# A change to a kernel

A Trainium2 kernel in raw Bass. Each change is traced through the code before it is run; then its result is given, and at the end why.

## The inputs

From the reference program:

~~~python
kernel_name = 'mk_dlrm_tower_d1_rec_r8_4334e6'
~~~

The reference program's inputs, by name, type and shape:

~~~text
dense_ctx: float32 [512, 16]
ids: int32 [512, 27]
tbl_0: float32 [125000, 128]
tbl_1: float32 [12500, 128]
tbl_2: float32 [12500, 128]
tbl_3: float32 [1250, 128]
tbl_4: float32 [12500, 128]
tbl_5: float32 [1000, 128]
tbl_6: float32 [12500, 128]
tbl_7: float32 [1250, 128]
tbl_8: float32 [1250, 128]
tbl_9: float32 [12500, 128]
tbl_10: float32 [1000, 128]
tbl_11: float32 [12500, 128]
tbl_12: float32 [1000, 128]
tbl_13: float32 [1250, 128]
tbl_14: float32 [12500, 128]
tbl_15: float32 [1250, 128]
tbl_16: float32 [1250, 128]
tbl_17: float32 [1250, 128]
tbl_18: float32 [1250, 128]
tbl_19: float32 [12500, 128]
tbl_20: float32 [1250, 128]
tbl_21: float32 [1250, 128]
tbl_22: float32 [1250, 128]
tbl_23: float32 [1000, 128]
tbl_24: float32 [1000, 128]
tbl_25: float32 [1000, 128]
tbl_26: float32 [1250, 128]
W_top1: float32 [367, 512]
b_top1: float32 [512]
W_top2: float32 [512, 256]
b_top2: float32 [256]
W_top3: float32 [256, 1]
~~~

## The kernel

This version passes the check below. Parts that the changes do not touch are left out, as marked.

~~~python
import concourse.bass as bass
from concourse import mybir
from contextlib import ExitStack
def dlrm_tower(nc, dense_rows, ids, picked_ids, gathered_tables, paired_tables, first_sizes, picked_tables,
               w1_chunks, b1_cols, w2, b2_cols, w3_cols, out):
    fp32 = mybir.dt.float32
    fp32r = mybir.dt.float32r
    i32 = mybir.dt.int32
    ALU = mybir.AluOpType
    ACT = mybir.ActivationFunctionType
    P = 128
    FG = len(gathered_tables) - LATE
    FP, B = picked_ids.shape
    F = FG + FP
    D = gathered_tables[0].shape[1]
    T = B // P
    S = 2
    G = P // S
    H = 4 // S
    R = P // H
    Q = S * H
    GH = G // H
    QUADS = []
    TILE_QUADS = []
# ... lines 25 to 29 left out
    PAIRS = len(pairs)
    HALF_QUADS = []
# ... lines 32 to 35 left out
    NQ = len(QUADS)
    def looked_up(k):
        return slice(P if k >= FP - LATE else 0, B)
    def how_many(k):
        return B - looked_up(k).start
    GB = 16 // S
    GU = 2 * GB
    U = GH // GU
    HP = P // U
    DN = dense_rows.shape[0]
    NC = len(CHUNKS)
    PAIR_ROWS = [sum(end - first for step, offset, first, end in chunk) for chunk in CHUNKS]
    DENSE_IN = 2
    DH = DN // DENSE_IN
    ROWS = [n + (DH if c < DENSE_IN else 0) for c, n in enumerate(PAIR_ROWS)]
    N1 = w2.shape[0] // P
    N2 = w2.shape[1] // P
    ORDER = [0, 2, 1, 3]
    V = P
    CH = [t.shape[0] // V for t in picked_tables]
    CM = max(CH)
    WARM_UP = 14
    BY_ACT = [2 if chunks == min(CH) and k > 0 else 3 for k, chunks in enumerate(CH)]
    HOT_SPLIT = 3
    TABLES = 3
    RING = 10
    DUE = [1, 2, 3, 4, 5, 6, 7, 8, 9]
    PROGRESS_AT = [0, 0, 0, 0, 1, 2, 3, 4, 5, 7, 8, 9, 10, 12, 13, 14,
# ... lines 64 to 66 left out
    DURING_PICKS = len(DUE)
    BY_CHUNK = (T - 1,)
    L1_SIGNALS = [0, 2, 4, 6]
    POOL_LAST_READS = [(0, 1, 2), (2,)]
    ctx = ExitStack()
    with ctx:
        def sb(name, shape, dt=fp32):
            return ctx.enter_context(nc.sbuf_tensor(name, shape, dt))
        def pb(name, shape, dt=fp32):
            return ctx.enter_context(nc.psum_tensor(name, shape, dt))
        def sem(name):
            return ctx.enter_context(nc.semaphore(name))
# ... lines 79 to 82 left out
        table = sb("table", [V, TABLES, CM, D])
        parts = sb("parts", [V, 2, 2, CM, D], fp32r)
        hot = sb("hot", [V, 2, CM, B], fp32r)
        ident = sb("ident", [P, P])
        rows = sb("rows", [P, RING, 4, D])
        ET = sb("ET", [P, T, G, F, S])
        gram = sb("gram", [P, 2, S, F, GH])
        zT = sb("zT", [P, T, NC, P])
        w1_sb = sb("w1_sb", [P, NC, N1 * P])
        w2_sb = sb("w2_sb", [P, N1, N2 * P])
        w3_sb = sb("w3_sb", [P, N2])
        b1_sb = sb("b1_sb", [P, N1])
        b2_sb = sb("b2_sb", [P, N2])
        h1 = sb("h1", [P, N1, P])
        h2 = sb("h2", [P, N2, P])
        y_sb = table[0:1, 0, 0:B // D, :].rearrange("o a d -> o (a d)")
        psT = pb("psT", [P, 2, 4, P])
        psG = pb("psG", [P, 2, 2, 512])
        psH = pb("psH", [P, 2, 4, P])
        def h1_psum(t, n):
            if t == 0:
                return psG[:, 1, n // 2, P * (n % 2):P * (n % 2 + 1)]
            return psG[:, n // 2, n % 2, 0:P] if t == T - 1 else psH[:, n // 2, n % 2, :]
        def h2_psum(t, n):
            return psH[:, n, 2, :] if t == T - 1 else psH[:, 0, 2 + n, :]
        def y_psum(t):
            return psH[0:1, 0 if t == T - 1 else 1, 3, :]
        def picked_psum(k):
            if k < FP - LATE:
                return psG[:, k % 2, 0, :]
            if k % 2 == 0:
                return psH[:, 0, 0:T - 1, :].rearrange("p t s -> p (t s)")
            return psG[:, 0, 0, 0:B - P]
        psN = psH[:, 1, 0, 0:2 * CM].rearrange("p (x c) -> p x c", x=2)
        last_gram = gram[:, (T - 1) % 2, :, :, :].rearrange("p s j g -> p (s j g)").rearrange(
            "p (u s j g) -> p u s j g", u=U, s=S, j=F)
        grams = nc.dram_tensor("pair_grams", (T - 1, S, G, F * GH), fp32, kind="Internal").ap()
        last_grams = nc.dram_tensor("last_pair_grams", (U, S, G, F * GU), fp32, kind="Internal").ap()
# ... lines 121 to 126 left out
        small_in = sem("small_in")
# ... lines 128 to 141 left out
        progress = sem("progress")
# ... lines 143 to 149 left out
        last_gram_out = [sem(f"last_gram_out_{u}") for u in range(U)]
        chunk_in = [[sem(f"chunk_in_{t}_{c}") for c in range(NC)] for t in range(T - 1)]
        last_chunk_in = [[sem(f"last_chunk_in_{u}_{c}") for c in range(NC)] for u in range(U)]
        pairs_ready = sem("pairs_ready")
        l1_done = sem("l1_done")
        l2_done = sem("l2_done")
        l3_done = sem("l3_done")
        h1_dve = sem("h1_dve")
        h1_act = sem("h1_act")
        h2_dve = sem("h2_dve")
        h2_act = sem("h2_act")
        y_ready = sem("y_ready")
        out_done = sem("out_done")
        def write_gram(eng, t, s):
            eng.dma_start(grams[t, s, :, :], gram[s:P:S, t % 2, s, :, :].rearrange("q j g -> q (j g)")
                          ).then_inc(gram_out[t], 16)
        def wait_written(eng, t):
            eng.wait_ge(gram_out[t], 16 * S)
        def read_pairs(eng, t, c):
            r = 0
            for step, offset, first, end in CHUNKS[c]:
                n = end - first
                src = grams[t, :, :, :].rearrange("s (h i) x -> (s h) (i x)", h=H)
                src = src[:, 0:step * GH * end].rearrange("q (m k g) -> k m q g", k=step, g=GH)
                eng.dma_start(zT[r:r + n, t, c, :].rearrange("r (q g) -> r q g", q=Q),
                              src[offset, first:end, :, :]).then_inc(chunk_in[t][c], 16)
                r += n
        def write_last_gram(eng, u, s):
            eng.dma_start(last_grams[u, s, :, :], last_gram[s:P:S, u, s, :, :].rearrange("q j g -> q (j g)")
                          ).then_inc(last_gram_out[u], 16)
        def wait_last_written(eng, u):
            eng.wait_ge(last_gram_out[u], 16 * S)
        def read_last_pairs(eng, u, c):
            r = 0
            for step, offset, first, end in CHUNKS[c]:
                n = end - first
                src = last_grams[u, :, :, :].rearrange("s (h i) x -> (s h) (i x)", h=H)
                src = src[:, 0:step * GU * end].rearrange("q (m k g) -> k m q g", k=step, g=GU)
                eng.dma_start(zT[r:r + n, T - 1, c, HP * u:HP * (u + 1)].rearrange("r (q g) -> r q g", q=Q),
                              src[offset, first:end, :, :]).then_inc(last_chunk_in[u][c], 16)
                r += n
        def row_number(k, c):
            return row_no[:, int(CH[k] != min(CH)), c:c + 1]
        BY_DVE = [n >= DURING_PICKS and n % 2 == 0 for n in range(NQ)]
        COPIES = [len({len(item) for item in items}) for t, items in QUADS]
        def wait_copied(eng, n):
            by_dve = sum(COPIES[x] for x in range(n) if BY_DVE[x])
            by_act = sum(COPIES[:n]) - by_dve
            if by_dve:
                eng.wait_ge(et_dve, by_dve)
            if by_act:
                eng.wait_ge(et_act, by_act)
# ... lines 202 to 214 left out
        def unit_views(m, bank):
            t, u = divmod(m, U)
            if t == T - 1:
                place = last_gram[:, u, :, :, GB * bank:GB * (bank + 1)]
            else:
                place = gram[:, t % 2, :, :, GU * u + GB * bank:GU * u + GB * (bank + 1)]
            return (place.rearrange("p s j g -> p g j s"),
                    psG[:, m % 2, bank, 0:GB * S * F].rearrange("p (g j s) -> p g j s", j=F, s=S))
        def units(t):
            return [("unit", U * t + u) for u in range(U)]
        def quads(a, b):
            return [("quad", n) for n in range(a, b)]
        def mlp(t):
            return [("layer1", t), ("layer2", t), ("layer2_end", t)]
        steps = units(0) + [("write", 0), ("pairs", 0), ("ready", FP - 1), ("pick", FP - 2)] + quads(9, 10) + [("pick", FP - 1), ("layer1", 0)]
        steps += quads(10, 12) + units(1) + [("write", 1)] + quads(12, 13) + [("layer2", 0), ("layer2_end", 0)] + quads(13, 15)
        steps += [("unit", 2 * U), ("layer3", 0), ("unit", 2 * U + 1), ("write", 2), ("unit", U * (T - 1)), ("write_last", 0)]
        steps += [("layer1", 1)] + quads(15, 16) + [("layer2", 1), ("layer2_end", 1)]
        steps += quads(16, 17) + [("layer3", 1), ("unit", U * T - 1), ("write_last", 1)]
        steps += mlp(2) + [("read_last", 1), ("layer3", T - 2), ("half", 0), ("half", 1),
                           ("relu1", T - 1), ("layer2", T - 1), ("layer3", T - 1)]
        block = ctx.enter_context(nc.Block())
        @block.sync
        def _(sp):
            sp.dma_start(ids_sb[:, :], ids).then_inc(ids_in, 16)
            for k in range(FP):
                if k >= TABLES:
                    sp.wait_ge(hot_ready, 2 * (k - TABLES + 1))
                    sp.wait_ge(last_hot_ready, k - TABLES + 1)
                if k > 0:
                    sp.dma_start(pick_ids[:, k % TABLES, :], picked_ids[k].partition_broadcast(V)
                                 ).then_inc(pick_ids_in[k], 16)
                if k >= TABLES:
                    sp.wait_ge(low_ready, 2 * (k - TABLES + 1))
                sp.dma_start(table[:, k % TABLES, 0:CH[k], :],
                             picked_tables[k].rearrange("(p c) d -> p c d", c=CH[k])).then_inc(table_in[k], 16)
                if k == FP - 3:
                    sp.dma_start(w1_sb[:, :, :], w1_chunks).then_inc(w1_in, 16)
                if k == TABLES - 1:
                    for c in range(DENSE_IN):
                        sp.dma_start(zT[PAIR_ROWS[c]:ROWS[c], :, c, :],
                                     dense_rows[DH * c:DH * (c + 1), :].rearrange("k (t p) -> k t p", p=P)).then_inc(dense_in, 16)
                    sp.dma_start(b1_sb[:, :], b1_cols).then_inc(small_in, 16)
                    sp.dma_start(b2_sb[:, :], b2_cols).then_inc(small_in, 16)
                    sp.dma_start(w3_sb[:, :], w3_cols).then_inc(small_in, 16)
            for t in range(T - 1):
                sp.wait_ge(gram_dve, U * (t + 1))
                sp.wait_ge(gram_act, U * (t + 1))
                write_gram(sp, t, 0)
                wait_written(sp, t)
                for c in range(NC):
                    read_pairs(sp, t, c)
                if t == 0:
                    sp.dma_start(w2_sb[:, :, :], w2.rearrange("(k p) n -> p k n", p=P)).then_inc(w2_in, 16)
            sp.wait_ge(gram_dve, U * T)
            sp.wait_ge(gram_act, U * T)
            write_last_gram(sp, U - 1, 0)
            wait_last_written(sp, U - 1)
            read_last_pairs(sp, U - 1, 0)
            sp.wait_ge(y_ready, T)
            sp.dma_start(out.rearrange("b o -> o b"), y_sb[:, :]).then_inc(out_done, 16)
            sp.wait_ge(out_done, 16)
        @block.gpsimd
        def _(pool):
            pool.memset(ident[:, :], 0.0).then_inc(ident_zero, 1)
            pool.wait_ge(ident_zero, 1)
            pool.affine_select(out=ident[:, :], in_=ident[:, :], compare_op=ALU.not_equal, fill=1.0, base=0,
                               pattern=[[-1, P]], channel_multiplier=1).then_inc(ident_ready, 1)
            for x, chunks in enumerate((min(CH), max(CH))):
                pool.iota(row_int[:, x, :], pattern=[[1, CM]], base=0, channel_multiplier=chunks
                          ).then_inc(row_int_ready, 1)
            pool.wait_ge(row_int_ready, 2)
            pool.wait_ge(ids_in, 16)
            number = 0
            for n in range(NQ):
                if n >= RING:
                    pool.wait_ge(filled, n - RING + 1)
                for x, item in enumerate(QUADS[n][1]):
                    if PROGRESS_AT[number] > 0:
                        pool.wait_ge(progress, PROGRESS_AT[number])
                    if len(item) == 1:
                        pool.indirect_dma_start(
                            out=rows[:, n % RING, x, :], out_offset=None, in_=gathered_tables[item[0]],
                            in_offset=bass.IndirectOffsetOnAxis(ap=ids_sb[:, number:number + 1], axis=0),
                        ).then_inc(gathered[n], 16)
                    else:
                        if number == T * FG + LATE - U * PAIRS:
                            pool.wait_ge(pairs_ready, len(set(first_sizes)))
                        pool.indirect_dma_start(
                            out=rows[:, n % RING, x, :], out_offset=None, in_=paired_tables[pairs.index(item)],
                            in_offset=bass.IndirectOffsetOnAxis(ap=ids_sb[:, number:number + 1], axis=0),
                        ).then_inc(gathered[n], 16)
                    number += 1
            for u in range(U):
                wait_last_written(pool, u)
                for c in POOL_LAST_READS[u]:
                    read_last_pairs(pool, u, c)
        @block.tensor
        def _(pe):
            def transposes(n):
                items = QUADS[n][1]
                pe.wait_ge(gathered[n], 16 * len(items))
                if n >= 2:
                    wait_copied(pe, n - 1)
                for x in range(len(items)):
                    last = pe.transpose(psT[:, n % 2, x, :], rows[:, n % RING, x, :], ident[:, :])
                last.then_inc(filled, 1)
            def pick(k):
                if k == FP - LATE + 1:
# ... lines 324 to 326 left out
                for x, ready in enumerate((high_ready, low_ready)):
# ... lines 328 to 331 left out
                    for c in range(CH[k]):
                        if x == 1 and c in (0, CH[k] // 2):
                            pe.wait_ge(ready, 2 * k + (1 if c == 0 else 2))
                        if k == 0 and x == 0 and c == CH[k] // 2:
                            pe.wait_ge(high_ready, 1)
                        if x == 0:
                            if c in (0, HOT_SPLIT):
                                pe.wait_ge(hot_ready, 2 * k + (1 if c == 0 else 2))
                            elif c == CH[k] - BY_ACT[k]:
                                pe.wait_ge(last_hot_ready, k + 1)
                        last = pe.matmul(picked_psum(k), parts[:, k % 2, x, c, :], hot[:, k % 2, c, looked_up(k)],
                                         start=x == 0 and c == 0, stop=x == 1 and c == CH[k] - 1)
                        if c == CH[k] // 2 - 1 or c == CH[k] - 1 - x:
                            last.then_inc(progress, 1)
                last.then_inc(picked, 1)
            def product_unit(m):
                t, u = divmod(m, U)
# ... lines 349 to 357 left out
                if m == 2 * U - 1:
                    pe.wait_ge(h1_dve, 2)
                    pe.wait_ge(h1_act, 2)
                for bank in range(2):
                    if m >= 2:
                        pe.wait_ge(gram_act if bank else gram_dve, m - 1)
                    for x in range(GB):
                        for h in range(H):
# ... lines 366 to 369 left out
                            if x == GB - 1:
                                last.then_inc(multiplied[h], 1)
                            if x == GB // 2 - 1 and h == H - 1:
                                last.then_inc(progress, 1)
            def layer1(t):
                if t == 0:
                    pe.wait_ge(w1_in, 16)
                    pe.wait_ge(dense_in, 16 * DENSE_IN)
                    pe.wait_ge(gram_dve, U)
                    pe.wait_ge(gram_act, U)
                for c in range(NC):
                    pe.wait_ge(chunk_in[t][c], 16 * len(CHUNKS[c]))
                if t > 0:
                    pe.wait_ge(y_ready, t)
                for n in range(N1):
                    for c in range(NC):
                        last = pe.matmul(h1_psum(t, n), w1_sb[0:ROWS[c], c, P * n:P * (n + 1)],
                                         zT[0:ROWS[c], t, c, :], start=c == 0, stop=c == NC - 1)
                        if c == 0:
                            last.then_inc(progress, 1)
                    if n % 2 == 1:
                        last.then_inc(l1_done, 1)
            def layer1_half(u):
                columns = slice(HP * u, HP * (u + 1))
                for c in range(NC):
                    pe.wait_ge(last_chunk_in[u][c], 16 * len(CHUNKS[c]))
                    for n in ORDER if c == NC - 1 else range(N1):
                        if u == 0 and c == 0:
                            pe.wait_ge(gram_act if n % 2 else gram_dve, U * T - 1 + n // 2)
                        last = pe.matmul(h1_psum(T - 1, n)[:, columns], w1_sb[0:ROWS[c], c, P * n:P * (n + 1)],
                                         zT[0:ROWS[c], T - 1, c, columns], start=c == 0, stop=c == NC - 1)
                        if u == U - 1 and c == NC - 1:
                            last.then_inc(l1_done, 1)
            def layer2(t, outputs):
                if t == 0:
                    pe.wait_ge(w2_in, 16)
                if t not in BY_CHUNK:
                    pe.wait_ge(h1_dve, 2 * (t + 1))
                    order = [(k, n) for n in outputs for k in range(N1)]
                else:
                    order = [(k, n) for n in outputs for k in ORDER]
                first, end = order[0][0], order[-1][0]
                for k, n in order:
                    if n == 0:
                        pe.wait_ge(h1_dve if k < 2 else h1_act, 2 * t + 1 + k % 2)
                    last = pe.matmul(h2_psum(t, n), w2_sb[:, k, P * n:P * (n + 1)], h1[:, k, :],
                                     start=k == first, stop=k == end)
                    if k == end:
                        last.then_inc(l2_done, 1)
                    elif k == first:
                        last.then_inc(progress, 1)
            def layer3(t):
                if t == 0:
                    pe.wait_ge(small_in, 48)
                elif t < T - 1:
                    pe.wait_ge(y_ready, t)
                for k in range(N2):
                    if k == 1 and t == T - 1:
                        pe.wait_ge(h2_act, 1)
                    else:
                        pe.wait_ge(h2_dve, N2 * t + k + 1)
                    last = pe.matmul(y_psum(t), w3_sb[:, k:k + 1], h2[:, k, :], start=k == 0, stop=k == N2 - 1)
                last.then_inc(l3_done, 1)
            pe.wait_ge(ident_ready, 1)
            for x in range(WARM_UP):
                pe.matmul(psH[:, 0, 0, :], ident[:, :], ident[:, :], start=True, stop=True)
            for x in range(FP - LATE):
                pick(x)
                for n in range(DURING_PICKS):
                    if DUE[n] == x:
                        transposes(n)
            for step, x in steps:
                if step == "pick":
                    pick(x)
                elif step == "unit":
                    product_unit(x)
                elif step == "quad":
                    transposes(x)
                elif step == "layer1":
                    layer1(x)
                elif step == "layer2":
                    layer2(x, range(1 if x < T - 1 else N2))
                elif step == "layer2_end":
                    layer2(x, range(1, N2))
                elif step == "layer3":
                    layer3(x)
                elif step == "half":
                    layer1_half(x)
        @block.vector
        def _(dve):
            def quad_copy(n):
                if BY_DVE[n]:
                    dve.wait_ge(filled, n + 1)
                    for to, of in quad_views(n):
                        dve.tensor_copy(to, of).then_inc(et_dve, 1)
            def make_hot(k):
                dve.wait_ge(pick_ids_in[k], 16)
                if k >= 2:
                    dve.wait_ge(picked, k - 1)
                own = CH[k] - BY_ACT[k]
                for first, end in ((0, HOT_SPLIT), (HOT_SPLIT, own)):
                    shape = [V, end - first, how_many(k)]
                    numbers = psN[:, int(CH[k] != min(CH)), first:end]
                    dve.tensor_tensor(hot[:, k % 2, first:end, looked_up(k)], pick_ids[:, k % TABLES, looked_up(k)].unsqueeze(1).to_broadcast(shape),
                                      numbers.unsqueeze(2).to_broadcast(shape), ALU.is_equal).then_inc(hot_ready, 1)
            def split_low(k):
                dve.wait_ge(high_ready, k + 1)
                half = CH[k] // 2
                for first, end in ((0, half), (half, CH[k])):
                    dve.tensor_tensor(parts[:, k % 2, 1, first:end, :], table[:, k % TABLES, first:end, :],
                                      parts[:, k % 2, 0, first:end, :], ALU.subtract).then_inc(low_ready, 1)
            def unit_copies(m):
                if m // U >= 2:
                    wait_written(dve, m // U - 2)
                for h in range(H):
                    dve.wait_ge(multiplied[h], 2 * m + 1)
                dve.tensor_copy(*unit_views(m, 0)).then_inc(gram_dve, 1)
            def relu1(t):
                for n in range(2):
                    dve.wait_ge(l1_done, L1_SIGNALS[t] + 1 + (2 * n if t in BY_CHUNK else 0))
                    dve.tensor_scalar(h1[:, n, :], h1_psum(t, n), b1_sb[:, n:n + 1], 0.0, ALU.add, ALU.max
                                      ).then_inc(h1_dve, 1)
            def relu2(t):
                if t < T - 1:
                    dve.wait_ge(l2_done, N2 * (t + 1))
                else:
                    dve.wait_ge(l2_done, N2 * t + 1)
                for n in range(N2 if t < T - 1 else 1):
                    dve.tensor_scalar(h2[:, n, :], h2_psum(t, n), b2_sb[:, n:n + 1], 0.0, ALU.add, ALU.max
                                      ).then_inc(h2_dve, 1)
            def take_y(t):
                dve.wait_ge(l3_done, t + 1)
                to, of = y_sb[:, P * t:P * (t + 1)], y_psum(t)
                if t == T - 1:
                    to = to.rearrange("o (s u x) -> o u s x", s=S, u=U)
                    of = of.rearrange("o (u s x) -> o u s x", s=S, u=U)
                dve.tensor_copy(to, of).then_inc(y_ready, 1)
            def second_ids():
                dve.wait_ge(ids_in, 16)
                first = T * FG + LATE - U * PAIRS
                ids_of_pairs = ids_sb[P // 2:P, first:first + U * PAIRS].rearrange("p (u x) -> p u x", u=U)
                for size in sorted(set(first_sizes)):
                    x = [y for y in range(PAIRS) if first_sizes[y] == size]
                    part = ids_of_pairs[:, :, x[0]:x[-1] + 1]
                    dve.tensor_scalar(part, part, size, None, ALU.add).then_inc(pairs_ready, 1)
            dve.memset(psG[:, :, 1, :], 0.0).then_inc(banks_zero, 1)
            dve.wait_ge(row_no_ready, 2)
            for k in range(FP - LATE + 1):
                make_hot(k)
                split_low(k)
            dve.wait_ge(small_in, 48)
            for step, x in steps:
                if step == "ready":
                    make_hot(x)
                    split_low(x)
                elif step == "pairs":
                    second_ids()
                elif step == "unit":
                    unit_copies(x)
                elif step == "quad":
                    quad_copy(x)
                elif step in ("layer1", "relu1"):
                    relu1(x)
                elif step == "layer2_end" or step == "layer2" and x == T - 1:
                    relu2(x)
                elif step == "layer3":
                    take_y(x)
        @block.scalar
        def _(act):
            def quad_copy(n):
                if not BY_DVE[n]:
                    act.wait_ge(filled, n + 1)
                    for to, of in quad_views(n):
                        act.copy(to, of).then_inc(et_act, 1)
            def pick_copy(k):
                act.wait_ge(picked, k + 1)
                tiles = how_many(k) // P
                act.copy(ET[:, T - tiles:T, :, F - 1 - k, :], picked_psum(k).rearrange("d (t s g) -> d t g s", t=tiles, s=S)
                         ).then_inc(picked_out, 1)
            def split_high(k):
                act.wait_ge(table_in[k], 16)
                if k >= 2:
                    act.wait_ge(picked, k - 1)
                half = CH[k] // 2
                if k == 0:
                    act.copy(parts[:, k % 2, 0, 0:half, :], table[:, k % TABLES, 0:half, :]).then_inc(first_half_ready, 1)
                    act.copy(parts[:, k % 2, 0, half:CH[k], :], table[:, k % TABLES, half:CH[k], :]).then_inc(high_ready, 1)
                else:
                    act.copy(parts[:, k % 2, 0, 0:CH[k], :], table[:, k % TABLES, 0:CH[k], :]).then_inc(high_ready, 1)
            def make_last_hot(k, first=0, end=None):
                act.wait_ge(pick_ids_in[k], 16)
                for c in range(CH[k] - BY_ACT[k], CH[k])[first:end]:
                    act.activation(hot[:, k % 2, c, looked_up(k)], pick_ids[:, k % TABLES, looked_up(k)], ACT.Abs, bias=row_number(k, c),
                                   scale=-1.0).then_inc(distance_ready, 1)
            def finish_last_hot(k):
                act.wait_ge(distance_ready, sum(BY_ACT[:k + 1]))
                last = hot[:, k % 2, CH[k] - BY_ACT[k]:CH[k], looked_up(k)]
                act.activation(last, last, ACT.Relu, bias=1.0, scale=-1.0).then_inc(last_hot_ready, 1)
            def unit_copies(m):
                if m // U >= 2:
                    wait_written(act, m // U - 2)
                for h in range(H):
                    act.wait_ge(multiplied[h], 2 * m + 2)
                act.copy(*unit_views(m, 1)).then_inc(gram_act, 1)
            def write_half(t):
                act.wait_ge(gram_dve, U * (t + 1))
                act.wait_ge(gram_act, U * (t + 1))
                write_gram(act, t, 1)
            def write_last_half(u):
                act.wait_ge(gram_dve, U * (T - 1) + u + 1)
                act.wait_ge(gram_act, U * (T - 1) + u + 1)
                if u < U - 1:
                    write_last_gram(act, u, 0)
                write_last_gram(act, u, 1)
            def read_last_half(u):
                wait_last_written(act, u)
                read_last_pairs(act, u, 1)
            def relu1(t):
                for n in range(2, 4):
                    act.wait_ge(l1_done, L1_SIGNALS[t] + 2 + (2 * (n - 2) if t in BY_CHUNK else 0))
                    act.activation(h1[:, n, :], h1_psum(t, n), ACT.Relu, bias=b1_sb[:, n:n + 1]).then_inc(h1_act, 1)
            def last_relu2():
                act.wait_ge(l2_done, N2 * T)
                act.activation(h2[:, 1, :], h2_psum(T - 1, 1), ACT.Relu, bias=b2_sb[:, 1:2]).then_inc(h2_act, 1)
            act.dma_start(pick_ids[:, 0, :], picked_ids[0].partition_broadcast(V)).then_inc(pick_ids_in[0], 16)
            act.wait_ge(row_int_ready, 2)
            act.copy(row_no[:, :, :], row_int[:, :, :]).then_inc(row_no_ready, 1)
            act.copy(psN, row_int[:, :, :]).then_inc(row_no_ready, 1)
            act.wait_ge(row_no_ready, 2)
            make_last_hot(0, 0, 2)
# ... lines 600 to 608 left out
                if x + 1 == FP - LATE:
                    finish_last_hot(x + 1)
                for n in range(DURING_PICKS):
                    if DUE[n] == x:
                        quad_copy(n)
            split_high(FP - LATE + 1)
            act.wait_ge(small_in, 48)
            for step, x in steps:
                if step == "ready":
                    if x > FP - LATE + 1:
                        split_high(x)
                    make_last_hot(x)
                    finish_last_hot(x)
                elif step == "pick":
                    pick_copy(x)
                elif step == "unit":
                    unit_copies(x)
                elif step == "quad":
                    quad_copy(x)
                elif step == "write":
                    write_half(x)
                elif step == "write_last":
                    write_last_half(x)
                elif step == "read_last":
                    read_last_half(x)
                elif step in ("layer1", "relu1"):
                    relu1(x)
                elif step == "layer2" and x == T - 1:
                    last_relu2()
def feature_order(sizes, picked):
    by_size = sorted(range(len(sizes)), key=lambda f: (-sizes[f], f))
    gather, pick = by_size[:-picked], by_size[-picked:]
    return gather, pick[::-1]
def chunk_rows(features, n_dense):
    n = len(features)
    def pair(i, j):
        a, b = sorted((features[i], features[j]))
        return a * n - a * (a + 1) // 2 + b - a - 1
    chunks = [[pair(*divmod(step * m + offset, n)) for step, offset, first, end in chunk for m in range(first, end)]
              for chunk in CHUNKS]
    for c in range(2):
        chunks[c] += [n * (n - 1) // 2 + x for x in range(n_dense // 2 * c, n_dense // 2 * (c + 1))]
    return [c + [-1] * (128 - len(c)) for c in chunks]
PICKED = 12
LATE = 2
CHUNKS = [[(7, 1, 0, 104), (28, 7, 0, 13)], [(7, 2, 0, 104), (28, 7, 13, 26)], [(7, 3, 0, 104), (28, 14, 0, 13)]]
def kernel(**inputs):
    import numpy as np
    import concourse.bacc as bacc
    from concourse.bass_utils import run_bass_kernel_spmd
    def columns(v):
        return np.ascontiguousarray(np.asarray(v).reshape(-1, 128).T)
    ids = np.asarray(inputs["ids"])
# ... lines 662 to 664 left out
    w1_chunks = np.zeros((128, len(CHUNKS), w1.shape[1]), w1.dtype)
# ... lines 666 to 670 left out
    last = len(ids) - 128
# ... lines 672 to 676 left out
    arrays = {
        "in_dense": np.ascontiguousarray(np.concatenate([dense[:, :last], dense_last], 1)),
        "in_ids": np.ascontiguousarray(np.concatenate(
            [ids[:128, gathered]] + [ids[b:b + 128, gather] for b in range(128, last, 128)]
            + [ids[last:, gather[:1]]] + paired_ids, 1)),
        "in_picked_ids": np.ascontiguousarray(ids[:, pick].T),
        "in_w1": w1_chunks,
        "in_b1": columns(inputs["b_top1"]),
        "in_w2": np.ascontiguousarray(inputs["W_top2"]),
        "in_b2": columns(inputs["b_top2"]),
        "in_w3": columns(inputs["W_top3"]),
    }
    for f in gather + pick:
        table = np.asarray(inputs[f"tbl_{f}"])
        if f in pick:
            table = np.concatenate([table, np.zeros((-len(table) % 128, table.shape[1]), table.dtype)])
        arrays[f"in_tbl_{f}"] = np.ascontiguousarray(table)
    for a, b in pairs:
        arrays[f"in_tbl_{a}_{b}"] = np.concatenate([np.asarray(inputs[f"tbl_{a}"]), np.asarray(inputs[f"tbl_{b}"])])
    nc = bacc.Bacc("TRN2", target_bir_lowering=False, num_devices=1)
    aps = {name: nc.dram_tensor(name, a.shape, mybir.dt.from_np(a.dtype), kind="ExternalInput").ap()
           for name, a in arrays.items()}
    out = nc.dram_tensor("out_y", (ids.shape[0], 1), mybir.dt.float32, kind="ExternalOutput").ap()
    dlrm_tower(nc, aps["in_dense"], aps["in_ids"], aps["in_picked_ids"],
               [aps[f"in_tbl_{f}"] for f in gathered], [aps[f"in_tbl_{a}_{b}"] for a, b in pairs],
               [inputs[f"tbl_{a}"].shape[0] for a, b in pairs], [aps[f"in_tbl_{f}"] for f in pick],
               aps["in_w1"], aps["in_b1"], aps["in_w2"], aps["in_b2"], aps["in_w3"], out)
    r = run_bass_kernel_spmd(nc, [arrays], core_ids=[0])
    return r.results[0]["out_y"]
~~~

## The check

Each version is built for the chip and then run in the instruction-level simulator with its race detector on. The run must end, and the outputs must be finite and agree with the reference within bounds. A version can fail by a data race, a semaphore race, a deadlock, NaN or inf, wrong values, a read of memory that it has not written, or a refusal by the build. The simulator fills memory that was never written with NaN and refuses most reads of bytes that still belong to an earlier tile.

## Change 1, to the kernel above

~~~diff
--- before.py
+++ after.py
@@ -2,7 +2,7 @@
 from concourse import mybir
 from contextlib import ExitStack
 def dlrm_tower(nc, dense_rows, ids, picked_ids, gathered_tables, paired_tables, first_sizes, picked_tables,
-               w1_chunks, b1_cols, w2, b2_cols, w3_cols, out):
+               w1_chunks, b1_cols, w2, b2_cols, b2_row, w3_cols, w3_row, out):
     fp32 = mybir.dt.float32
     fp32r = mybir.dt.float32r
     i32 = mybir.dt.int32
@@ -95,7 +95,12 @@
         b2_sb = sb("b2_sb", [P, N2])
         h1 = sb("h1", [P, N1, P])
         h2 = sb("h2", [P, N2, P])
-        y_sb = table[0:1, 0, 0:B // D, :].rearrange("o a d -> o (a d)")
+        b2_rows = sb("b2_rows", [P, N2 * P])
+        w3_rows = sb("w3_rows", [P, N2 * P])
+        h2_rows = sb("h2_rows", [P, N2 * P])
+        y_cols = sb("y_cols", [P, T - 1])
+        y_rows = sb("y_rows", [T - 1, P])
+        y_sb = table[0:1, 0, 0, 0:P]
         psT = pb("psT", [P, 2, 4, P])
         psG = pb("psG", [P, 2, 2, 512])
         psH = pb("psH", [P, 2, 4, P])
@@ -103,10 +108,11 @@
             if t == 0:
                 return psG[:, 1, n // 2, P * (n % 2):P * (n % 2 + 1)]
             return psG[:, n // 2, n % 2, 0:P] if t == T - 1 else psH[:, n // 2, n % 2, :]
-        def h2_psum(t, n):
-            return psH[:, n, 2, :] if t == T - 1 else psH[:, 0, 2 + n, :]
-        def y_psum(t):
-            return psH[0:1, 0 if t == T - 1 else 1, 3, :]
+        h2_rows_psum = psH[:, 0, 2:4, :].rearrange("p n s -> p (n s)")
+        def last_h2_psum(n):
+            return psH[:, n, 2, :]
+        y_psum = psH[0:1, 0, 3, :]
+        y_rows_psum = psT[0:T - 1, 0, 0, :]
         def picked_psum(k):
             if k < FP - LATE:
                 return psG[:, k % 2, 0, :]
@@ -156,6 +162,10 @@
         l3_done = sem("l3_done")
         h1_dve = sem("h1_dve")
         h1_act = sem("h1_act")
+        rows_added = sem("rows_added")
+        y_cols_ready = sem("y_cols_ready")
+        y_turned = sem("y_turned")
+        y_rows_ready = sem("y_rows_ready")
         h2_dve = sem("h2_dve")
         h2_act = sem("h2_act")
         y_ready = sem("y_ready")
@@ -224,15 +234,11 @@
             return [("unit", U * t + u) for u in range(U)]
         def quads(a, b):
             return [("quad", n) for n in range(a, b)]
-        def mlp(t):
-            return [("layer1", t), ("layer2", t), ("layer2_end", t)]
         steps = units(0) + [("write", 0), ("pairs", 0), ("ready", FP - 1), ("pick", FP - 2)] + quads(9, 10) + [("pick", FP - 1), ("layer1", 0)]
-        steps += quads(10, 12) + units(1) + [("write", 1)] + quads(12, 13) + [("layer2", 0), ("layer2_end", 0)] + quads(13, 15)
-        steps += [("unit", 2 * U), ("layer3", 0), ("unit", 2 * U + 1), ("write", 2), ("unit", U * (T - 1)), ("write_last", 0)]
-        steps += [("layer1", 1)] + quads(15, 16) + [("layer2", 1), ("layer2_end", 1)]
-        steps += quads(16, 17) + [("layer3", 1), ("unit", U * T - 1), ("write_last", 1)]
-        steps += mlp(2) + [("read_last", 1), ("layer3", T - 2), ("half", 0), ("half", 1),
-                           ("relu1", T - 1), ("layer2", T - 1), ("layer3", T - 1)]
+        steps += quads(10, 12) + units(1) + [("write", 1)] + quads(12, 13) + [("layer2", 0)] + quads(13, 15)
+        steps += units(2) + [("write", 2), ("unit", U * (T - 1)), ("write_last", 0)]
+        steps += [("layer1", 1)] + quads(15, 16) + [("layer2", 1)] + quads(16, 17) + [("unit", U * T - 1), ("write_last", 1)]
+        steps += [("layer1", 2), ("layer2", 2), ("read_last", 1), ("turn", 0), ("last_layer1", T - 1), ("last_layer2", 0), ("last_layer3", 0)]
         block = ctx.enter_context(nc.Block())
         @block.sync
         def _(sp):
@@ -257,6 +263,8 @@
                     sp.dma_start(b1_sb[:, :], b1_cols).then_inc(small_in, 16)
                     sp.dma_start(b2_sb[:, :], b2_cols).then_inc(small_in, 16)
                     sp.dma_start(w3_sb[:, :], w3_cols).then_inc(small_in, 16)
+                    sp.dma_start(b2_rows[:, :], b2_row.partition_broadcast(P)).then_inc(small_in, 16)
+                    sp.dma_start(w3_rows[:, :], w3_row.partition_broadcast(P)).then_inc(small_in, 16)
             for t in range(T - 1):
                 sp.wait_ge(gram_dve, U * (t + 1))
                 sp.wait_ge(gram_act, U * (t + 1))
@@ -271,9 +279,11 @@
             write_last_gram(sp, U - 1, 0)
             wait_last_written(sp, U - 1)
             read_last_pairs(sp, U - 1, 0)
-            sp.wait_ge(y_ready, T)
-            sp.dma_start(out.rearrange("b o -> o b"), y_sb[:, :]).then_inc(out_done, 16)
-            sp.wait_ge(out_done, 16)
+            sp.wait_ge(y_rows_ready, 1)
+            sp.dma_start(out[0:B - P, :].rearrange("(t p) o -> t (p o)", p=P), y_rows[:, :]).then_inc(out_done, 16)
+            sp.wait_ge(y_ready, 1)
+            sp.dma_start(out[B - P:B, :].rearrange("p o -> o p"), y_sb).then_inc(out_done, 16)
+            sp.wait_ge(out_done, 32)
         @block.gpsimd
         def _(pool):
             pool.memset(ident[:, :], 0.0).then_inc(ident_zero, 1)
@@ -379,8 +389,6 @@
                     pe.wait_ge(gram_act, U)
                 for c in range(NC):
                     pe.wait_ge(chunk_in[t][c], 16 * len(CHUNKS[c]))
-                if t > 0:
-                    pe.wait_ge(y_ready, t)
                 for n in range(N1):
                     for c in range(NC):
                         last = pe.matmul(h1_psum(t, n), w1_sb[0:ROWS[c], c, P * n:P * (n + 1)],
@@ -389,47 +397,46 @@
                             last.then_inc(progress, 1)
                     if n % 2 == 1:
                         last.then_inc(l1_done, 1)
-            def layer1_half(u):
-                columns = slice(HP * u, HP * (u + 1))
+            def last_layer1():
                 for c in range(NC):
-                    pe.wait_ge(last_chunk_in[u][c], 16 * len(CHUNKS[c]))
+                    for u in range(U):
+                        pe.wait_ge(last_chunk_in[u][c], 16 * len(CHUNKS[c]))
                     for n in ORDER if c == NC - 1 else range(N1):
-                        if u == 0 and c == 0:
+                        if c == 0:
                             pe.wait_ge(gram_act if n % 2 else gram_dve, U * T - 1 + n // 2)
-                        last = pe.matmul(h1_psum(T - 1, n)[:, columns], w1_sb[0:ROWS[c], c, P * n:P * (n + 1)],
-                                         zT[0:ROWS[c], T - 1, c, columns], start=c == 0, stop=c == NC - 1)
-                        if u == U - 1 and c == NC - 1:
+                        last = pe.matmul(h1_psum(T - 1, n), w1_sb[0:ROWS[c], c, P * n:P * (n + 1)],
+                                         zT[0:ROWS[c], T - 1, c, :], start=c == 0, stop=c == NC - 1)
+                        if c == NC - 1:
                             last.then_inc(l1_done, 1)
-            def layer2(t, outputs):
+            def layer2_rows(t):
                 if t == 0:
                     pe.wait_ge(w2_in, 16)
-                if t not in BY_CHUNK:
-                    pe.wait_ge(h1_dve, 2 * (t + 1))
-                    order = [(k, n) for n in outputs for k in range(N1)]
                 else:
-                    order = [(k, n) for n in outputs for k in ORDER]
-                first, end = order[0][0], order[-1][0]
-                for k, n in order:
-                    if n == 0:
-                        pe.wait_ge(h1_dve if k < 2 else h1_act, 2 * t + 1 + k % 2)
-                    last = pe.matmul(h2_psum(t, n), w2_sb[:, k, P * n:P * (n + 1)], h1[:, k, :],
-                                     start=k == first, stop=k == end)
-                    if k == end:
+                    pe.wait_ge(rows_added, t)
+                for k in range(N1):
+                    pe.wait_ge(h1_dve if k < 2 else h1_act, 2 * t + 1 + k % 2)
+                    last = pe.matmul(h2_rows_psum, h1[:, k, :], w2_sb[:, k, :], start=k == 0, stop=k == N1 - 1)
+                    if k == N1 - 1:
                         last.then_inc(l2_done, 1)
-                    elif k == first:
+                    elif k != 1:
                         last.then_inc(progress, 1)
-            def layer3(t):
-                if t == 0:
-                    pe.wait_ge(small_in, 48)
-                elif t < T - 1:
-                    pe.wait_ge(y_ready, t)
+            def last_layer2():
+                pe.wait_ge(rows_added, T - 1)
+                for n in range(N2):
+                    for k in ORDER:
+                        if n == 0:
+                            pe.wait_ge(h1_dve if k < 2 else h1_act, 2 * (T - 1) + 1 + k % 2)
+                        last = pe.matmul(last_h2_psum(n), w2_sb[:, k, P * n:P * (n + 1)], h1[:, k, :],
+                                         start=k == ORDER[0], stop=k == ORDER[-1])
+                    last.then_inc(l2_done, 1)
+            def last_layer3():
                 for k in range(N2):
-                    if k == 1 and t == T - 1:
-                        pe.wait_ge(h2_act, 1)
-                    else:
-                        pe.wait_ge(h2_dve, N2 * t + k + 1)
-                    last = pe.matmul(y_psum(t), w3_sb[:, k:k + 1], h2[:, k, :], start=k == 0, stop=k == N2 - 1)
+                    pe.wait_ge(h2_act if k else h2_dve, 1)
+                    last = pe.matmul(y_psum, w3_sb[:, k:k + 1], h2[:, k, :], start=k == 0, stop=k == N2 - 1)
                 last.then_inc(l3_done, 1)
+            def turn_y():
+                pe.wait_ge(y_cols_ready, T - 1)
+                pe.transpose(y_rows_psum, y_cols[:, :], ident[:, :]).then_inc(y_turned, 1)
             pe.wait_ge(ident_ready, 1)
             for x in range(WARM_UP):
                 pe.matmul(psH[:, 0, 0, :], ident[:, :], ident[:, :], start=True, stop=True)
@@ -448,13 +455,16 @@
                 elif step == "layer1":
                     layer1(x)
                 elif step == "layer2":
-                    layer2(x, range(1 if x < T - 1 else N2))
-                elif step == "layer2_end":
-                    layer2(x, range(1, N2))
-                elif step == "layer3":
-                    layer3(x)
-                elif step == "half":
-                    layer1_half(x)
+                    layer2_rows(x)
+                elif step == "turn":
+                    turn_y()
+                elif step == "last_layer1":
+                    last_layer1()
+                elif step == "last_layer2":
+                    last_layer2()
+                elif step == "last_layer3":
+                    pe.wait_ge(small_in, 80)
+                    last_layer3()
         @block.vector
         def _(dve):
             def quad_copy(n):
@@ -489,21 +499,22 @@
                     dve.wait_ge(l1_done, L1_SIGNALS[t] + 1 + (2 * n if t in BY_CHUNK else 0))
                     dve.tensor_scalar(h1[:, n, :], h1_psum(t, n), b1_sb[:, n:n + 1], 0.0, ALU.add, ALU.max
                                       ).then_inc(h1_dve, 1)
-            def relu2(t):
-                if t < T - 1:
-                    dve.wait_ge(l2_done, N2 * (t + 1))
-                else:
-                    dve.wait_ge(l2_done, N2 * t + 1)
-                for n in range(N2 if t < T - 1 else 1):
-                    dve.tensor_scalar(h2[:, n, :], h2_psum(t, n), b2_sb[:, n:n + 1], 0.0, ALU.add, ALU.max
-                                      ).then_inc(h2_dve, 1)
-            def take_y(t):
-                dve.wait_ge(l3_done, t + 1)
-                to, of = y_sb[:, P * t:P * (t + 1)], y_psum(t)
-                if t == T - 1:
-                    to = to.rearrange("o (s u x) -> o u s x", s=S, u=U)
-                    of = of.rearrange("o (u s x) -> o u s x", s=S, u=U)
-                dve.tensor_copy(to, of).then_inc(y_ready, 1)
+            def finish_rows(t):
+                dve.wait_ge(l2_done, t + 1)
+                dve.tensor_tensor(h2_rows[:, :], h2_rows_psum, b2_rows[:, :], ALU.add).then_inc(rows_added, 1)
+                dve.wait_ge(rows_added, t + 1)
+                dve.scalar_tensor_tensor(h2_rows[:, :], h2_rows[:, :], 0.0, w3_rows[:, :], ALU.max, ALU.mult,
+                                         accum_out=y_cols[:, t:t + 1]).then_inc(y_cols_ready, 1)
+            def take_rows():
+                dve.wait_ge(y_turned, 1)
+                dve.tensor_copy(y_rows[:, :], y_rows_psum).then_inc(y_rows_ready, 1)
+            def last_relu2():
+                dve.wait_ge(l2_done, T)
+                dve.tensor_scalar(h2[:, 0, :], last_h2_psum(0), b2_sb[:, 0:1], 0.0, ALU.add, ALU.max).then_inc(h2_dve, 1)
+            def take_y():
+                dve.wait_ge(l3_done, 1)
+                dve.tensor_copy(y_sb.rearrange("o (s u x) -> o u s x", s=S, u=U),
+                                y_psum.rearrange("o (u s x) -> o u s x", s=S, u=U)).then_inc(y_ready, 1)
             def second_ids():
                 dve.wait_ge(ids_in, 16)
                 first = T * FG + LATE - U * PAIRS
@@ -517,7 +528,7 @@
             for k in range(FP - LATE + 1):
                 make_hot(k)
                 split_low(k)
-            dve.wait_ge(small_in, 48)
+            dve.wait_ge(small_in, 80)
             for step, x in steps:
                 if step == "ready":
                     make_hot(x)
@@ -528,12 +539,16 @@
                     unit_copies(x)
                 elif step == "quad":
                     quad_copy(x)
-                elif step in ("layer1", "relu1"):
+                elif step in ("layer1", "last_layer1"):
                     relu1(x)
-                elif step == "layer2_end" or step == "layer2" and x == T - 1:
-                    relu2(x)
-                elif step == "layer3":
-                    take_y(x)
+                elif step == "layer2":
+                    finish_rows(x)
+                elif step == "turn":
+                    take_rows()
+                elif step == "last_layer2":
+                    last_relu2()
+                elif step == "last_layer3":
+                    take_y()
         @block.scalar
         def _(act):
             def quad_copy(n):
@@ -589,8 +604,8 @@
                     act.wait_ge(l1_done, L1_SIGNALS[t] + 2 + (2 * (n - 2) if t in BY_CHUNK else 0))
                     act.activation(h1[:, n, :], h1_psum(t, n), ACT.Relu, bias=b1_sb[:, n:n + 1]).then_inc(h1_act, 1)
             def last_relu2():
-                act.wait_ge(l2_done, N2 * T)
-                act.activation(h2[:, 1, :], h2_psum(T - 1, 1), ACT.Relu, bias=b2_sb[:, 1:2]).then_inc(h2_act, 1)
+                act.wait_ge(l2_done, T + 1)
+                act.activation(h2[:, 1, :], last_h2_psum(1), ACT.Relu, bias=b2_sb[:, 1:2]).then_inc(h2_act, 1)
             act.dma_start(pick_ids[:, 0, :], picked_ids[0].partition_broadcast(V)).then_inc(pick_ids_in[0], 16)
             act.wait_ge(row_int_ready, 2)
             act.copy(row_no[:, :, :], row_int[:, :, :]).then_inc(row_no_ready, 1)
@@ -612,7 +627,7 @@
                     if DUE[n] == x:
                         quad_copy(n)
             split_high(FP - LATE + 1)
-            act.wait_ge(small_in, 48)
+            act.wait_ge(small_in, 80)
             for step, x in steps:
                 if step == "ready":
                     if x > FP - LATE + 1:
@@ -631,9 +646,9 @@
                     write_last_half(x)
                 elif step == "read_last":
                     read_last_half(x)
-                elif step in ("layer1", "relu1"):
+                elif step in ("layer1", "last_layer1"):
                     relu1(x)
-                elif step == "layer2" and x == T - 1:
+                elif step == "last_layer2":
                     last_relu2()
 def feature_order(sizes, picked):
     by_size = sorted(range(len(sizes)), key=lambda f: (-sizes[f], f))
@@ -684,7 +699,9 @@
         "in_b1": columns(inputs["b_top1"]),
         "in_w2": np.ascontiguousarray(inputs["W_top2"]),
         "in_b2": columns(inputs["b_top2"]),
+        "in_b2_row": np.ascontiguousarray(np.asarray(inputs["b_top2"]).reshape(-1)),
         "in_w3": columns(inputs["W_top3"]),
+        "in_w3_row": np.ascontiguousarray(np.asarray(inputs["W_top3"]).reshape(-1)),
     }
     for f in gather + pick:
         table = np.asarray(inputs[f"tbl_{f}"])
@@ -700,6 +717,6 @@
     dlrm_tower(nc, aps["in_dense"], aps["in_ids"], aps["in_picked_ids"],
                [aps[f"in_tbl_{f}"] for f in gathered], [aps[f"in_tbl_{a}_{b}"] for a, b in pairs],
                [inputs[f"tbl_{a}"].shape[0] for a, b in pairs], [aps[f"in_tbl_{f}"] for f in pick],
-               aps["in_w1"], aps["in_b1"], aps["in_w2"], aps["in_b2"], aps["in_w3"], out)
+               aps["in_w1"], aps["in_b1"], aps["in_w2"], aps["in_b2"], aps["in_b2_row"], aps["in_w3"], aps["in_w3_row"], out)
     r = run_bass_kernel_spmd(nc, [arrays], core_ids=[0])
     return r.results[0]["out_y"]
~~~

### Trace

1. Hunks in order.
   - Signature: adds `b2_row`, `w3_row`.
   - SBUF: adds `b2_rows`, `w3_rows`, `h2_rows` (256 fp32 per partition each), `y_cols` [128, T-1], `y_rows` [T-1, 128]; `y_sb` becomes 128 values in `table`.
   - PSUM: `h2_rows_psum` is the second half of psH bank 0; `last_h2_psum(n)` is psH bank n; `y_psum` is in psH bank 0; `y_rows_psum` is in psT bank 0.
   - Semaphores: `rows_added`, `y_cols_ready`, `y_turned`, `y_rows_ready`.
   - `steps`: drops `layer2_end`, `layer3` for the first tiles and `half`; adds `turn` and the `last_*` steps.
   - Sync: two more `small_in` loads, two output stores.
   - PE: `layer1` loses its `y_ready` wait; `layer1_half` becomes `last_layer1`; `layer2` becomes `layer2_rows` and loses `pe.wait_ge(h1_dve, 2 * (t + 1))`; `last_layer2`, `last_layer3`, `turn_y` appear.
   - DVE: `finish_rows`, `take_rows`, `last_relu2`, `take_y`. ACT: new thresholds. Host: two flat arrays.

2. Constants. `L1_SIGNALS` has four entries and `BY_CHUNK = (T - 1,)`, so T = 4, B = 512. S = 2, H = 2, GH = 32, GB = 8, GU = 16, U = 2. `relu1` covers n = 0..3, so N1 = 4; the two h2 columns give N2 = 2. Lines 349 to 357 of `product_unit` and `quad_views` are left out.

3. Loads. `b2_row.partition_broadcast(P)` fills [128, 256], as does `w3_row`. There are now five `small_in` loads, 5 x 16 = 80, and all three waits say 80. The waiters need the full total, so no partial count can mislead them. DVE waits before its `steps` loop, hence before the first `finish_rows`. Writers of the new row constants are in place.

4. Space. Growth per partition is 3 x 1024 + 12 + 512 bytes, under 4 KiB. The total is not formed here; CM and F come from the inputs. PSUM holds the same eight banks.

5. Operand legality. `pe.matmul(h2_rows_psum, h1[:, k, :], w2_sb[:, k, :], ...)` has 128 stationary columns and 256 moving columns, giving [128, 256] in half a bank. That is samples by outputs, which agrees with bias and weight rows broadcast over partitions. `tensor_tensor` takes one PSUM and one SBUF input. The `scalar_tensor_tensor` takes two SBUF inputs, both starting at partition 0. `y_cols` [128, 3] transposed by `ident` gives [3, 128], matching `psT[0:3, 0, 0, :]`.

6. Is the fused row result right? h2_rows gets sum plus bias; `dve.wait_ge(rows_added, t + 1)` orders that write before the second operation, which forms max(x, 0) * w3 and accumulates along the row into column t. `turn_y` waits for 3 of `y_cols_ready`, so all columns are written before PE reads them.

7. `progress`: the old layer 2 made one increment per output, two per tile. The new one increments at k = 0 and k = 2, since k = 1 is skipped and k = 3 goes to `l2_done`. Two per tile is kept, so the gather thresholds remain reachable.

8. `l2_done`: tiles 0 to 2 give one each, and `finish_rows(t)` waits t + 1. `last_layer2` raises it to 4, which DVE waits for as T, then 5, which ACT waits for as T + 1. Counts agree.

9. Can `layer1(1)` write psH bank 0 while `finish_rows(0)` reads it, now that `y_ready` is gone? PE first runs unit 6, which waits `gram_dve` >= 5. DVE signals the fifth after `unit_copies(4)`, which follows `finish_rows(0)`, itself held by `rows_added` >= 1. The read is finished, so this is ordered.

10. The same for `layer1(2)` against `finish_rows(1)`. Unit 7 waits only `gram_dve` >= 6, which DVE reached before `finish_rows(1)`. Unit 7 also consumes quad 16, copied by DVE (16 is even and >= 9) after `finish_rows(1)`; the wait for that copy would be in the omitted lines. This one is left open.

11. Now the wait removed from layer 2. Which bank does each access use?
   - `h1_psum(t, n)` for t = 1, 2 is `psH[:, n // 2, n % 2, :]`; n = 0 and n = 1 both lie in psH bank 0, columns 0 to 255.
   - `h2_rows_psum` is `psH[:, 0, 2:4, :]`, bank 0, columns 256 to 511.
   - DVE's `relu1(t)` reads n = 0, increments `h1_dve` to 2t + 1, then reads n = 1 and increments to 2t + 2.
   - PE's `layer2_rows(t)` at k = 0 waits `h1_dve` >= 2t + 1 and at once writes bank 0.

12. Trip t = 0: `h1_psum(0, n)` is in psG, so bank 0 of psH is not being read by `relu1(0)`. Earlier, `pick(10)` used psH bank 0 and ACT read it; unit 3 waits `h1_act` >= 2, which ACT reaches after that copy. Tile 0 is clean.

13. Trip t = 1: after `layer1(1)` PE runs only quad 15 before `layer2(1)`. `transposes(15)` waits for copies of quads 0 to 13, none of which follow `relu1(1)`. `rows_added` >= 1 belongs to tile 0. So PE may pass with `h1_dve` = 3, while DVE's read of `psH[:, 0, 1, :]` is unfinished.

14. Trip t = 2: `("layer1", 2), ("layer2", 2)` are adjacent. `rows_added` >= 2 was raised before `relu1(2)`. PE may go on as soon as `h1_dve` becomes 5, when DVE may only be beginning the n = 1 read. The wait for 6 appears only at k = 1, after the k = 0 matmul has issued. The matmul writes all 128 partitions, so every quadrant overlaps.

15. Do disjoint columns excuse it? The Trainium skill's PSUM page says that two engines on one bank and quadrant at once collide whatever the columns, and that guarding must be by bank, not address. The removed `pe.wait_ge(h1_dve, 2 * (t + 1))` was the only line giving that order. This is an unordered bank access.

16. The last tile. `last_layer1` writes psG banks under `gram_dve`/`gram_act` thresholds 7 and 8. `last_layer2` writes psH bank 0 after `rows_added` >= 3, and bank 1 afterwards. ACT reads bank 1 while `last_layer3` writes bank 0, which DVE has released through `h2_dve` >= 1. No further conflict there.

17. Output: `y_rows` goes to rows 0 to 383, `y_sb` to 384 to 511; the `(s u x)` rearrangement of the last tile is kept. `out_done` is awaited at 32, both stores in full.

18. Forecast: no cycle of waits and no wrong count shows. The fault expected first is the PE write of `h2_rows_psum` at k = 0 against DVE's `relu1` read of n = 1 in the same psH bank, at tiles 1 and 2, with nothing ordering them. Values would look right where no collision disturbs them, so the report should be of a race.

Verdict before the run: it fails with a data race (chance of passing: 7 in 100).

### Result

The version failed with a data race.

~~~text
PsumBankConflict: PSUM bank conflict (core 0): PE WRITE(psH) and the earlier DVE READ(psH) both use PSUM bank 6, partitions 0-31, and nothing orders them: the earlier instruction is DVE instruction #67 and engine PE is only synchronized with DVE instructions through #66.
Prior Instruction I-1371 : DVE TensorScalarPtr wait:S[l1_done]>=3 out=[dt.float32@h1_set+128:[[512, 128], [1, 128]]] in=[dt.float32@psH_set+128:[[1024, 128], [1, 128]], dt.float32@b1_sb_set+1:[[4, 128], [1, 1]], 0] op0=AluOpType.add reverse0=False op1=AluOpType.max reverse1=False apply_transpose=False is_tensor_scalar_addr=False is_scalar_tensor_tensor=False is_tensor_tensor_scan=False negate_second_output=False  update:S[h1_dve]++1
Current Instruction I-1125 :  PE Matmult wait:S[h1_dve]>=3 out=[dt.float32@psH_set+256:[[1024, 128], [1, 256]]] in=[dt.float32@w2_sb_set:[[1024, 128], [1, 256]], dt.float32@h1_set:[[512, 128], [1, 128]]] start_tensor_calc=True stop_tensor_calc=False tile_size=(128, 128) tile_position=(0, 0)  update:S[progress]++1
~~~

## Trying a fix

Steps 11, 13 and 15 found this. DVE #67 reads psH+128, and its `l1_done` >= 3 marks tile 1. PE's write at psH+256 waits only for `h1_dve` >= 3, hence "through #66". Before k = 0 the repair must require `2 * (t + 1)`, which also covers tile 2.

~~~diff
--- before.py
+++ after.py
@@ -414,4 +414,5 @@
                 else:
                     pe.wait_ge(rows_added, t)
+                pe.wait_ge(h1_dve, 2 * (t + 1))
                 for k in range(N1):
                     pe.wait_ge(h1_dve if k < 2 else h1_act, 2 * t + 1 + k % 2)
~~~

Both DVE reads of psH bank 0 finish before `h1_dve` reaches 2t + 2, so the k = 0 write is ordered at tiles 1 and 2. `relu1(t)` needs only `l1_done`, already signalled by PE, so no cycle arises, and no count or space changes. The remaining risk is step 10: `layer1(2)` after `finish_rows(1)` likely rests on an omitted wait for quad 16. A pass is expected. Chance of passing: 87 in 100.

The patched version passed the check.

The pass confirms that the restored wait orders the tile 1 pair; the same line covers tile 2. No chip ran it. The patch cures the fault and gives up an overlap: at tiles 1 and 2 the k = 0 matmul can no longer run beside DVE's n = 1 relu.

## Why change 1 failed

The deciding rule is the Trainium skill's PSUM page: order engines by bank and quadrant, since disjoint columns still collide. There a PE write against a VectorE read raises `PSUM_COLLISION` and the reader mostly gets wrong data, so a chip run that overlaps them is harmed (not run). Before the change, `pe.wait_ge(h1_dve, 2 * (t + 1))` ahead of every layer-2 matmul of tiles 0 to 2 protected the pair.

The trace in hindsight. The trace's forecast was right, by the right cause. Steps 11 and 13 decided it.

Step 7 is false in "Two per tile is kept": it holds for tiles 0 to 2, but `last_layer2` makes no `progress` increment, where the old `layer2(T - 1, ...)` made two. The patched version leaves that function alone and ends, so no gather needed them.

The failing run stopped at tile 1. Step 14's trip at tile 2 is the same pair of lines and was not reached in the failing version.

Step 10 rested on left-out lines of `product_unit`. The patched version adds no wait to `layer1(2)` and passes with the race detector on, so that access raised no report; the order probably comes from a wait for the copy of quad 16, which the printed lines do not show.

To carry over. When a rewrite replaces a wait for all of an engine's PSUM reads by one wait per operand, check which bank and quadrants each matmul writes: its operand may be ready while the engine that made it still reads other columns there.
